# A change to a kernel

A Trainium2 kernel in raw Bass. Each change is traced through the code before it is run; then its result is given, and at the end why.

## The inputs

The reference program's inputs, by name, type and shape:

~~~text
dense_ctx: float32 [1024, 16]
ids: int32 [1024, 39]
tbl_0: float32 [125000, 16]
tbl_1: float32 [1000, 16]
tbl_2: float32 [1250, 16]
tbl_3: float32 [1000, 16]
tbl_4: float32 [1000, 16]
tbl_5: float32 [1000, 16]
tbl_6: float32 [125000, 16]
tbl_7: float32 [1000, 16]
tbl_8: float32 [125000, 16]
tbl_9: float32 [1250, 16]
tbl_10: float32 [12500, 16]
tbl_11: float32 [1000, 16]
tbl_12: float32 [12500, 16]
tbl_13: float32 [125000, 16]
tbl_14: float32 [125000, 16]
tbl_15: float32 [1250, 16]
tbl_16: float32 [1000, 16]
tbl_17: float32 [12500, 16]
tbl_18: float32 [1250, 16]
tbl_19: float32 [12500, 16]
tbl_20: float32 [12500, 16]
tbl_21: float32 [1000, 16]
tbl_22: float32 [1000, 16]
tbl_23: float32 [1250, 16]
tbl_24: float32 [1000, 16]
tbl_25: float32 [1000, 16]
tbl_26: float32 [1000, 16]
tbl_27: float32 [1000, 16]
tbl_28: float32 [1000, 16]
tbl_29: float32 [12500, 16]
tbl_30: float32 [125000, 16]
tbl_31: float32 [1000, 16]
tbl_32: float32 [125000, 16]
tbl_33: float32 [125000, 16]
tbl_34: float32 [1000, 16]
tbl_35: float32 [12500, 16]
tbl_36: float32 [1250, 16]
tbl_37: float32 [125000, 16]
tbl_38: float32 [125000, 16]
W_top1: float32 [272, 512]
b_top1: float32 [512]
W_top2: float32 [512, 256]
b_top2: float32 [256]
W_top3: float32 [256, 1]
L0_rec_w0: float32 [39, 39, 128]
L0_rec_w1: float32 [39, 64, 128]
L0_rec_w2: float32 [39, 64, 128]
L0_rec_b0: float32 [128]
L0_rec_b1: float32 [128]
L0_rec_b2: float32 [128]
~~~

## The kernel

This version passes the check below.

~~~python
from contextlib import ExitStack
import concourse.bass as bass
from concourse import mybir
P = 128
F32 = mybir.dt.float32
I32 = mybir.dt.int32
ALU = mybir.AluOpType
ACT = mybir.ActivationFunctionType
AX = mybir.AxisListType
BATCH, FIELDS, DIM = 1024, 39, 16
SIZE = 128
HALF = SIZE // 2
DENSE, TOP1, TOP2 = 16, 512, 256
BT = P
NBT = BATCH // BT
DT = 4
COLS = DT * BT
TPB = DIM // DT
TILES = NBT * TPB
DELTAS = FIELDS // 2 + 1
REP0 = 3
ROWS0 = REP0 * FIELDS
CH0 = -(-DELTAS // REP0)
LAST0 = (DELTAS - REP0 * (CH0 - 1)) * FIELDS
R, C = 8, 16
NI = -(-FIELDS // R)
NJ = HALF // C
CHK = NI * NJ
PER_STEP = CH0 + 2 * CHK
RING = 6
T_SLOTS = 4
A_SLOTS = 4
def layers_of(step):
    return [(layer, step - layer) for layer in range(3) if 0 <= step - layer < TILES]
def count_of(layer):
    return CH0 if layer == 0 else CHK
def slot_of(layer, c):
    return (c + (0, CH0, CH0 + CHK)[layer]) % RING
def number_products():
    first, back, last, n = {}, {}, {}, 0
    for step in range(TILES + 2):
        for layer, _ in layers_of(step):
            first[step, layer] = n
            for c in range(count_of(layer)):
                s = slot_of(layer, c)
                back[step, layer, c] = n - last[s] if s in last else None
                last[s] = n
                n += 1
    return first, back
FIRST, BACK = number_products()
def known(i):
    return type(i) is int
def tile_exists(i, j, lag):
    return not known(i) or 0 <= TPB * i + j - lag < TILES
def product_number(i, j, layer, c=0):
    if known(i):
        return FIRST[TPB * i + j, layer] + c
    return (i - 1) * (TPB * PER_STEP) + (FIRST[TPB + j, layer] + c)
def product_back(i, j, layer, c):
    return BACK[(TPB * i + j if known(i) else TPB + j), layer, c]
for _s in range(TPB, TPB * (NBT - 1)):
    for _l in range(3):
        assert FIRST[_s, _l] == FIRST[TPB + _s % TPB, _l] + (_s // TPB - 1) * TPB * PER_STEP
        for _c in range(count_of(_l)):
            assert BACK[_s, _l, _c] == BACK[TPB + _s % TPB, _l, _c]
def turn(i, j, lag, slots):
    return i * (TPB // slots) + (j - lag) // slots
def build(nc, tables, ids, ident, w0a, w0b, w1, w2, biases, dense_t, wt1, wt1d, wt2, wt3, out):
    ctx = ExitStack()
    with ctx:
        def sb(name, shape, dt=F32):
            return ctx.enter_context(nc.sbuf_tensor(name, shape, dt))
        def pb(name, shape):
            return ctx.enter_context(nc.psum_tensor(name, shape, F32))
        def sem(name):
            return ctx.enter_context(nc.semaphore(name))
        id_sb = sb("id_sb", [P, P])
        w0_sb = sb("w0_sb", [ROWS0, CH0, SIZE])
        w0b_sb = sb("w0b_sb", [ROWS0, CH0, SIZE])
        w1_sb = sb("w1_sb", [P, CHK, SIZE])
        w2_sb = sb("w2_sb", [P, CHK, SIZE])
        bias_sb = sb("bias_sb", [P, 9])
        dense_sb = sb("dense_sb", [DENSE, BATCH])
        wt1_sb = sb("wt1_sb", [P, 2, TOP1])
        wt1d_sb = sb("wt1d_sb", [DENSE, TOP1])
        wt2_sb = sb("wt2_sb", [P, TOP1 // P, TOP2])
        wt3_sb = sb("wt3_sb", [P, TOP2 // P])
        idx = sb("idx", [P, FIELDS], I32)
        gathered = sb("gathered", [P, FIELDS, DIM])
        emb = sb("emb", [P, DIM, ROWS0])
        x0 = sb("x0", [ROWS0, T_SLOTS, COLS])
        x0_rot = sb("x0_rot", [ROWS0, 2, CH0, COLS])
        x0_spread = sb("x0_spread", [P, A_SLOTS, NI, COLS])
        x1 = sb("x1", [HALF, 2, COLS])
        x2 = sb("x2", [P, 2, COLS])
        x1_spread = sb("x1_spread", [P, 2, NJ, COLS])
        x2_spread = sb("x2_spread", [P, 2, NJ, COLS])
        prod = sb("prod", [P, RING, COLS])
        direct = sb("direct", [P, 4, COLS])
        direct2 = sb("direct2", [P, 2, COLS])
        part = sb("part", [P, 2, BT, TPB])
        pooled = sb("pooled", [P, 2, BT])
        h1 = sb("h1", [P, TOP1 // P, BT])
        h2 = sb("h2", [P, TOP2 // P, BT])
        y = sb("y", [1, BATCH])
        z = [pb(f"z{layer}", [SIZE, COLS]) for layer in range(3)]
        turned = pb("turned", [P, 2, COLS])
        h1_ps = pb("h1_ps", [P, TOP1 // P, BT])
        h2_ps = pb("h2_ps", [P, TOP2 // P, BT])
        y_ps = pb("y_ps", [1, COLS])
        w0_landed = sem("w0_landed")
        w_landed = sem("w_landed")
        bias_landed = sem("bias_landed")
        id_landed = sem("id_landed")
        top_landed = sem("top_landed")
        w0_summed = sem("w0_summed")
        idx_landed = sem("idx_landed")
        rows_free = sem("rows_free")
        ids_there = sem("ids_there")
        rows_gathered = sem("rows_gathered")
        emb_ready = sem("emb_ready")
        tile_turned = sem("tile_turned")
        x0_ready = sem("x0_ready")
        rot_landed = [sem(f"rot_landed{s}") for s in range(2)]
        spread_landed = [sem(f"spread_landed{s}") for s in range(A_SLOTS)]
        x1_spread_landed = [sem(f"x1_spread_landed{s}") for s in range(2)]
        x2_spread_landed = [sem(f"x2_spread_landed{s}") for s in range(2)]
        x0_saved = sem("x0_saved")
        x1_saved = sem("x1_saved")
        x2_saved = sem("x2_saved")
        product_made = sem("product_made")
        product_used = sem("product_used")
        z_done = [sem(f"z{layer}_done") for layer in range(3)]
        x1_ready = sem("x1_ready")
        x2_ready = sem("x2_ready")
        direct_ready = [sem(f"direct{layer}_ready") for layer in range(3)]
        direct_summed = sem("direct_summed")
        direct2_summed = sem("direct2_summed")
        pooled_ready = sem("pooled_ready")
        h1_done = sem("h1_done")
        h1_ready = sem("h1_ready")
        h2_done = sem("h2_done")
        h2_ready = sem("h2_ready")
        y_done = sem("y_done")
        y_ready = sem("y_ready")
        out_written = sem("out_written")
        x0_dram = nc.dram_tensor("x0_dram", (T_SLOTS, 2 * FIELDS, COLS), F32, kind="Internal")
        x1_dram = nc.dram_tensor("x1_dram", (2, HALF, COLS), F32, kind="Internal")
        x2_dram = nc.dram_tensor("x2_dram", (2, HALF, COLS), F32, kind="Internal")
        block = ctx.enter_context(nc.Block())
        @block.sync
        def _(sp):
            sp.dma_start(id_sb[:], ident).then_inc(id_landed, 16)
            sp.dma_start(bias_sb[:], biases).then_inc(bias_landed, 16)
            sp.dma_start(w0_sb[:], w0a).then_inc(w0_landed, 16)
            sp.dma_start(w0b_sb[:], w0b).then_inc(w0_landed, 16)
            sp.dma_start(w1_sb[:], w1).then_inc(w_landed, 16)
            sp.dma_start(w2_sb[:], w2).then_inc(w_landed, 16)
            for dst, src in ((dense_sb, dense_t), (wt1_sb, wt1), (wt1d_sb, wt1d), (wt2_sb, wt2), (wt3_sb, wt3)):
                sp.dma_start(dst[:], src).then_inc(top_landed, 16)
            def save_x0(i, j, lag):
                slot = (j - lag) % T_SLOTS
                sp.wait_ge(x0_ready, TPB * i + j - lag + 1)
                sp.dma_start(x0_dram[slot], x0[0:2 * FIELDS, slot, :]).then_inc(x0_saved, 16)
            def rotate_x0(i, j, lag):
                slot, r_slot = (j - lag) % T_SLOTS, (j - lag) % 2
                sp.wait_ge(x0_saved, 16 * (TPB * i + j - lag + 1))
                for r in range(REP0):
                    chunks = CH0 if r < LAST0 // FIELDS else CH0 - 1
                    src = bass.AP(x0_dram, (slot * 2 * FIELDS + r) * COLS,
                                  [[COLS, FIELDS], [REP0 * COLS, chunks], [1, COLS]])
                    sp.dma_start(x0_rot[r * FIELDS:(r + 1) * FIELDS, r_slot, 0:chunks, :],
                                 src).then_inc(rot_landed[r_slot], 16)
            def spread_x0(i, j, lag):
                slot = (j - lag) % T_SLOTS
                src = bass.AP(x0_dram, slot * 2 * FIELDS * COLS, [[0, C], [NI * COLS, R], [1, NI * COLS]])
                sp.dma_start(x0_spread[:, slot, :, :].rearrange("p i n -> p (i n)"),
                             src).then_inc(spread_landed[slot], 16)
            def save_half(i, j, lag, x, ready, dram, saved):
                slot = (j - lag) % 2
                sp.wait_ge(ready, TPB * i + j - lag + 1)
                sp.dma_start(dram[slot], x[:, slot, :]).then_inc(saved, 16)
            def spread_half(i, j, lag, dram, saved, spread, landed):
                slot = (j - lag) % 2
                sp.wait_ge(saved, 16 * (TPB * i + j - lag + 1))
                src = bass.AP(dram, slot * HALF * COLS, [[NJ * COLS, C], [0, R], [1, NJ * COLS]])
                sp.dma_start(spread[:, slot, :, :].rearrange("p j n -> p (j n)"),
                             src).then_inc(landed[slot], 16)
            def step(i, j):
                if tile_exists(i, j, -1):
                    save_x0(i, j, -1)
                if tile_exists(i, j, 0):
                    save_half(i, j, 0, x1, x1_ready, x1_dram, x1_saved)
                if tile_exists(i, j, -1):
                    rotate_x0(i, j, -1)
                if tile_exists(i, j, 0):
                    spread_half(i, j, 0, x1_dram, x1_saved, x1_spread, x1_spread_landed)
                if tile_exists(i, j, -1):
                    spread_x0(i, j, -1)
                if tile_exists(i, j, 1):
                    save_half(i, j, 1, x2[HALF:P], x2_ready, x2_dram, x2_saved)
                    spread_half(i, j, 1, x2_dram, x2_saved, x2_spread, x2_spread_landed)
            save_x0(0, 0, 0)
            rotate_x0(0, 0, 0)
            spread_x0(0, 0, 0)
            for j in range(TPB):
                step(0, j)
            with sp.Fori(1, NBT - 1) as i:
                for j in range(TPB):
                    step(i, j)
            for j in range(TPB + 1):
                step(NBT - 1, j)
            sp.wait_ge(y_ready, NBT)
            sp.dma_start(out.rearrange("b o -> o b"), y[:]).then_inc(out_written, 16)
            sp.wait_ge(out_written, 16)
        @block.gpsimd
        def _(pool):
            def gather(b):
                if not known(b) or b > 0:
                    pool.wait_ge(emb_ready, REP0 * b)
                    pool.sem_inc(rows_free, 1)
                pool.dma_start(idx[:], ids[b]).then_inc(idx_landed, 16)
                pool.wait_ge(idx_landed, 16 * (b + 1))
                pool.sem_inc(ids_there, 1)
                for f in range(FIELDS):
                    pool.indirect_dma_start(gathered[:, f, :], None, tables[f],
                                            bass.IndirectOffsetOnAxis(idx[:, f:f + 1], 0)
                                            ).then_inc(rows_gathered, 16)
            gather(0)
            with pool.Fori(1, NBT) as b:
                gather(b)
        @block.tensor
        def _(pe):
            def turn_tile(i, j, lag):
                q, bank = (j - lag) % TPB, (j - lag) % 2
                pe.wait_ge(emb_ready, REP0 * (turn(i, j, lag, TPB) + 1))
                if tile_exists(i, j, lag + 2):
                    pe.wait_ge(x0_ready, TPB * i + j - lag - 1)
                for d in range(DT):
                    mm = nc.tensor.transpose(turned[0:ROWS0, bank, d * BT:(d + 1) * BT],
                                             emb[:, q * DT + d, :], id_sb[:])
                mm.then_inc(tile_turned, 1)
            def interact(i, j, layer):
                t = TPB * i + j - layer
                if tile_exists(i, j, layer + 1):
                    pe.wait_ge(direct_ready[layer], t)
                    if layer < 2:
                        pe.wait_ge((x1_ready, x2_ready)[layer], t)
                for c in range(count_of(layer)):
                    rows, w = P, (w0_sb, w1_sb, w2_sb)[layer]
                    if layer == 0:
                        rows = ROWS0 if c < CH0 - 1 else LAST0
                    pe.wait_ge(product_made, product_number(i, j, layer, c) + 1)
                    mm = nc.tensor.matmul(z[layer][:], w[0:rows, c, :], prod[0:rows, slot_of(layer, c), :],
                                          start=(c == 0), stop=(c == count_of(layer) - 1))
                    mm.then_inc(product_used, 1)
                pe.wait_ge(product_used, product_number(i, j, layer, count_of(layer)))
                pe.sem_inc(z_done[layer], 1)
            def top1(b):
                pe.wait_ge(pooled_ready, 2 * (b + 1))
                if not known(b) or b > 0:
                    pe.wait_ge(h1_ready, 4 * b)
                for m in range(TOP1 // P):
                    for k in range(2):
                        nc.tensor.matmul(h1_ps[:, m, :], wt1_sb[:, k, m * P:(m + 1) * P], pooled[:, k, :],
                                         start=(k == 0), stop=False)
                    mm = nc.tensor.matmul(h1_ps[:, m, :], wt1d_sb[:, m * P:(m + 1) * P],
                                          dense_sb[:, bass.ds(b * BT, BT)], start=False, stop=True)
                mm.then_inc(h1_done, 1)
            def top2(b):
                pe.wait_ge(h1_ready, 4 * (b + 1))
                if not known(b) or b > 0:
                    pe.wait_ge(h2_ready, 2 * b)
                for m in range(TOP2 // P):
                    for k in range(TOP1 // P):
                        mm = nc.tensor.matmul(h2_ps[:, m, :], wt2_sb[:, k, m * P:(m + 1) * P], h1[:, k, :],
                                              start=(k == 0), stop=(k == TOP1 // P - 1))
                mm.then_inc(h2_done, 1)
            def top3(b):
                pe.wait_ge(h2_ready, 2 * (b + 1))
                if not known(b) or b > 0:
                    pe.wait_ge(y_ready, b)
                for k in range(TOP2 // P):
                    mm = nc.tensor.matmul(y_ps[:, 0:BT], wt3_sb[:, k:k + 1], h2[:, k, :],
                                          start=(k == 0), stop=(k == TOP2 // P - 1))
                mm.then_inc(y_done, 1)
            def step(i, j):
                top = (not known(i) or i > 0)
                if tile_exists(i, j, 0):
                    interact(i, j, 0)
                if tile_exists(i, j, -2):
                    turn_tile(i, j, -2)
                if top and j == 3:
                    top3(i - 1)
                if tile_exists(i, j, 1):
                    interact(i, j, 1)
                if top and j == 2:
                    top1(i - 1)
                if tile_exists(i, j, 2):
                    interact(i, j, 2)
                if top and j == 2:
                    top2(i - 1)
            pe.wait_ge(id_landed, 16)
            turn_tile(0, 0, 0)
            turn_tile(0, 1, 0)
            pe.wait_ge(w0_summed, 1)
            pe.wait_ge(w_landed, 32)
            pe.wait_ge(top_landed, 80)
            for j in range(TPB):
                step(0, j)
            with pe.Fori(1, NBT - 1) as i:
                for j in range(TPB):
                    step(i, j)
            for j in range(TPB + 2):
                if j < TPB:
                    step(NBT - 1, j)
                elif j == TPB:
                    interact(NBT - 1, j, 1)
                    interact(NBT - 1, j, 2)
                else:
                    interact(NBT - 1, j, 2)
            top1(NBT - 1)
            top2(NBT - 1)
            top3(NBT - 1)
        @block.vector
        def _(dve):
            def products(i, j, layer):
                lag = layer
                if layer == 0:
                    dve.wait_ge(rot_landed[j % 2], 16 * REP0 * (turn(i, j, 0, 2) + 1))
                else:
                    a = (j - lag) % A_SLOTS
                    dve.wait_ge(spread_landed[a], 16 * (turn(i, j, lag, A_SLOTS) + 1))
                    b = (j - lag) % 2
                    landed = (x1_spread_landed, x2_spread_landed)[layer - 1][b]
                    dve.wait_ge(landed, 16 * (turn(i, j, lag, 2) + 1))
                for c in range(count_of(layer)):
                    back = product_back(i, j, layer, c)
                    if back is not None:
                        dve.wait_ge(product_used, product_number(i, j, layer, c) - back + 1)
                    if layer == 0:
                        rows = ROWS0 if c < CH0 - 1 else LAST0
                        left, right = x0[0:rows, j % T_SLOTS, :], x0_rot[0:rows, j % 2, c, :]
                    else:
                        rows = P
                        spread = (x1_spread, x2_spread)[layer - 1]
                        left, right = x0_spread[:, a, c // NJ, :], spread[:, b, c % NJ, :]
                    nc.vector.tensor_tensor(prod[0:rows, slot_of(layer, c), :], left, right,
                                            ALU.mult).then_inc(product_made, 1)
            def sum_direct(i, j):
                t = TPB * i + j - 2
                dve.wait_ge(direct_ready[0], t + 1)
                dve.wait_ge(direct_ready[1], t + 1)
                nc.vector.tensor_reduce(part[:, 0, :, (j - 2) % TPB],
                                        direct[:, (j - 2) % 4, :].rearrange("p (d b) -> p b d", d=DT),
                                        AX.X, ALU.add).then_inc(direct_summed, 1)
            def sum_direct2(i, j):
                t = TPB * i + j - 3
                dve.wait_ge(direct_ready[2], t + 1)
                nc.vector.tensor_reduce(part[:, 1, :, (j - 3) % TPB],
                                        direct2[:, (j - 3) % 2, :].rearrange("p (d b) -> p b d", d=DT),
                                        AX.X, ALU.add).then_inc(direct2_summed, 1)
            def pool_batch_tile(b, layer01):
                if layer01:
                    dve.wait_ge(direct_summed, TPB * (b + 1))
                else:
                    dve.wait_ge(direct2_summed, TPB * (b + 1))
                if not known(b) or b > 0:
                    dve.wait_ge(h1_done, b)
                k = 0 if layer01 else 1
                nc.vector.tensor_reduce(pooled[:, k, :], part[:, k, :, :],
                                        AX.X, ALU.add).then_inc(pooled_ready, 1)
            def step(i, j):
                top = (not known(i) or i > 0)
                if tile_exists(i, j, 0):
                    products(i, j, 0)
                if tile_exists(i, j, 2):
                    sum_direct(i, j)
                    if j == 1 and top:
                        pool_batch_tile(i - 1, True)
                if tile_exists(i, j, 3):
                    sum_direct2(i, j)
                    if j == 2 and top:
                        pool_batch_tile(i - 1, False)
                if tile_exists(i, j, 1):
                    products(i, j, 1)
                if tile_exists(i, j, 2):
                    products(i, j, 2)
            dve.wait_ge(w0_landed, 32)
            nc.vector.tensor_tensor(w0_sb[:], w0_sb[:], w0b_sb[:], ALU.add).then_inc(w0_summed, 1)
            for j in range(TPB):
                step(0, j)
            with dve.Fori(1, NBT - 1) as i:
                for j in range(TPB):
                    step(i, j)
            for j in range(TPB):
                step(NBT - 1, j)
            last = NBT - 1
            sum_direct(last, 4)
            sum_direct2(last, 4)
            products(last, 4, 1)
            products(last, 4, 2)
            sum_direct(last, 5)
            pool_batch_tile(last, True)
            sum_direct2(last, 5)
            products(last, 5, 2)
            sum_direct2(last, 6)
            pool_batch_tile(last, False)
        @block.scalar
        def _(act):
            def leave(i, j, layer):
                t, jt = TPB * i + j - layer, j - layer
                act.wait_ge(z_done[layer], t + 1)
                zl, b = z[layer], bias_sb[:, layer:layer + 1]
                if layer == 2:
                    nc.scalar.activation(direct2[:, jt % 2, :], zl[:], ACT.Relu,
                                         bias=b).then_inc(direct_ready[2], 1)
                    return
                on = slice(0, HALF) if layer == 0 else slice(HALF, P)
                stay = slice(HALF, P) if layer == 0 else slice(0, HALF)
                x, ready = ((x1, x1_ready), (x2, x2_ready))[layer]
                nc.scalar.activation(x[on, jt % 2, :], zl[on, :], ACT.Relu,
                                     bias=b[on, :]).then_inc(ready, 1)
                nc.scalar.activation(direct[stay, jt % 4, :], zl[stay, :], ACT.Relu,
                                     bias=b[stay, :]).then_inc(direct_ready[layer], 1)
            def order_rows(b):
                act.wait_ge(rows_gathered, 16 * FIELDS * (b + 1))
                if not known(b) or b > 0:
                    act.wait_ge(tile_turned, TPB * b)
                for r in range(REP0):
                    nc.scalar.copy(emb[:, :, r * FIELDS:(r + 1) * FIELDS],
                                   gathered[:].rearrange("p f d -> p d f")).then_inc(emb_ready, 1)
            def take_x0(i, j, lag):
                t = TPB * i + j - lag
                act.wait_ge(tile_turned, t + 1)
                nc.scalar.copy(x0[:, (j - lag) % T_SLOTS, :],
                               turned[0:ROWS0, (j - lag) % 2, :]).then_inc(x0_ready, 1)
            def relu_top(b, src, dst, chunks, done, ready, col, read, reads):
                act.wait_ge(done, b + 1)
                if not known(b) or b > 0:
                    act.wait_ge(read, reads * b)
                for m in range(chunks):
                    nc.scalar.activation(dst[:, m, :], src[:, m, :], ACT.Relu,
                                         bias=bias_sb[:, col + m:col + m + 1]).then_inc(ready, 1)
            def relu_top1(b):
                relu_top(b, h1_ps, h1, TOP1 // P, h1_done, h1_ready, 3, h2_done, 1)
            def relu_top2(b):
                relu_top(b, h2_ps, h2, TOP2 // P, h2_done, h2_ready, 3 + TOP1 // P, y_done, 1)
            def take_y(b):
                act.wait_ge(y_done, b + 1)
                nc.scalar.copy(y[:, bass.ds(b * BT, BT)], y_ps[:, 0:BT]).then_inc(y_ready, 1)
            def step(i, j):
                top = (not known(i) or i > 0)
                if tile_exists(i, j, 0):
                    leave(i, j, 0)
                if tile_exists(i, j, -2):
                    take_x0(i, j, -2)
                if j == 1 and (not known(i) or i < NBT - 1):
                    order_rows(i + 1)
                if top and j == 3:
                    take_y(i - 1)
                if tile_exists(i, j, 1):
                    leave(i, j, 1)
                if top and j == 2:
                    relu_top1(i - 1)
                if tile_exists(i, j, 2):
                    leave(i, j, 2)
                if top and j == 2:
                    relu_top2(i - 1)
            act.wait_ge(bias_landed, 16)
            order_rows(0)
            take_x0(0, 0, 0)
            take_x0(0, 1, 0)
            for j in range(TPB):
                step(0, j)
            with act.Fori(1, NBT - 1) as i:
                for j in range(TPB):
                    step(i, j)
            last = NBT - 1
            for j in range(TPB):
                step(last, j)
            leave(last, 4, 1)
            leave(last, 4, 2)
            leave(last, 5, 2)
            relu_top1(last)
            relu_top2(last)
            take_y(last)
def kernel(**inputs):
    import numpy as np
    import concourse.bacc as bacc
    from concourse.bass_utils import run_bass_kernel_spmd
    given = {k: np.asarray(v) for k, v in inputs.items()}
    w0 = given["L0_rec_w0"]
    w0a = np.zeros((ROWS0, CH0, SIZE), w0.dtype)
    w0b = np.zeros((ROWS0, CH0, SIZE), w0.dtype)
    h = np.arange(FIELDS)
    for delta in range(DELTAS):
        rows, c = slice(delta % REP0 * FIELDS, (delta % REP0 + 1) * FIELDS), delta // REP0
        w0a[rows, c] = w0[h, (h + delta) % FIELDS]
        if delta:
            w0b[rows, c] = w0[(h + delta) % FIELDS, h]
    def spread_weights(w):
        padded = np.zeros((R * NI, HALF, SIZE), w.dtype)
        padded[:FIELDS] = w
        return padded.reshape(R, NI, C, NJ, SIZE).transpose(2, 0, 1, 3, 4).reshape(P, CHK, SIZE)
    def swap(w, axis):
        return np.concatenate([w.take(range(HALF, SIZE), axis), w.take(range(HALF), axis)], axis)
    def columns(v):
        return v.reshape(-1, P).T
    t1 = given["W_top1"]
    arrays = {
        "ids": given["ids"].reshape(NBT, BT, FIELDS),
        "ident": np.eye(P, dtype=np.float32),
        "w0a": w0a,
        "w0b": w0b,
        "w1": spread_weights(swap(given["L0_rec_w1"], 2)),
        "w2": spread_weights(given["L0_rec_w2"]),
        "biases": np.concatenate([columns(v) for v in (given["L0_rec_b0"], swap(given["L0_rec_b1"], 0),
                                                       given["L0_rec_b2"], given["b_top1"], given["b_top2"])], 1),
        "dense_t": given["dense_ctx"].T,
        "wt1": np.stack([np.concatenate([t1[HALF:2 * HALF], t1[:HALF]]), t1[P:2 * P]], 1),
        "wt1d": t1[2 * P:],
        "wt2": given["W_top2"].reshape(TOP1 // P, P, TOP2).transpose(1, 0, 2),
        "wt3": given["W_top3"].reshape(TOP2 // P, P).T,
    }
    for f in range(FIELDS):
        arrays[f"tbl_{f}"] = given[f"tbl_{f}"]
    arrays = {k: np.ascontiguousarray(v) for k, v in arrays.items()}
    nc = bacc.Bacc("TRN2", target_bir_lowering=False, num_devices=1)
    aps = {k: nc.dram_tensor(k, v.shape, mybir.dt.from_np(v.dtype), kind="ExternalInput").ap()
           for k, v in arrays.items()}
    out = nc.dram_tensor("out", (BATCH, 1), F32, kind="ExternalOutput").ap()
    tables = [aps.pop(f"tbl_{f}") for f in range(FIELDS)]
    build(nc, tables, out=out, **aps)
    r = run_bass_kernel_spmd(nc, [arrays], core_ids=[0])
    return r.results[0]["out"]
~~~

## The check

Each version is built for the chip and then run in the instruction-level simulator with its race detector on. The run must end, and the outputs must be finite and agree with the reference within bounds. A version can fail by a data race, a semaphore race, a deadlock, NaN or inf, wrong values, a read of memory that it has not written, or a refusal by the build. The simulator fills memory that was never written with NaN and refuses most reads of bytes that still belong to an earlier tile.

## Change 1, to the kernel above

~~~diff
--- before.py
+++ after.py
@@ -3,6 +3,7 @@
 from concourse import mybir
 P = 128
 F32 = mybir.dt.float32
+F32R = mybir.dt.float32r
 I32 = mybir.dt.int32
 ALU = mybir.AluOpType
 ACT = mybir.ActivationFunctionType
@@ -21,51 +22,70 @@
 REP0 = 3
 ROWS0 = REP0 * FIELDS
 CH0 = -(-DELTAS // REP0)
-LAST0 = (DELTAS - REP0 * (CH0 - 1)) * FIELDS
 R, C = 8, 16
 NI = -(-FIELDS // R)
 NJ = HALF // C
 CHK = NI * NJ
-PER_STEP = CH0 + 2 * CHK
-RING = 6
+PAIR = 2
+GROUPS = (-(-CH0 // PAIR), CHK // PAIR, CHK // PAIR)
+PLACE0 = (0, GROUPS[0], GROUPS[0] + GROUPS[1])
+PER_STEP = sum(GROUPS)
+SPLIT = (1, 3, 6, 8)
+NSPLIT = len(SPLIT)
+LO_LAG = 2
+RING = 4
+PARTS = 2
 T_SLOTS = 4
 A_SLOTS = 4
+assert PER_STEP % RING == 0 and NSPLIT % PARTS == 0 and CHK % PAIR == 0 and NJ % PAIR == 0
+WHOLE_CHUNKS = [c for c in range(CHK) if c // PAIR not in SPLIT]
+SPLIT_CHUNKS = [c for c in range(CHK) if c // PAIR in SPLIT]
+def chunks_of(layer, g):
+    return range(PAIR * g, min(PAIR * g + PAIR, CH0 if layer == 0 else CHK))
+def is_split(layer, g):
+    return layer > 0 and g in SPLIT
+def slot_of(layer, g):
+    return (PLACE0[layer] + g) % RING
 def layers_of(step):
     return [(layer, step - layer) for layer in range(3) if 0 <= step - layer < TILES]
-def count_of(layer):
-    return CH0 if layer == 0 else CHK
-def slot_of(layer, c):
-    return (c + (0, CH0, CH0 + CHK)[layer]) % RING
-def number_products():
-    first, back, last, n = {}, {}, {}, 0
+def number_groups():
+    t = {k: {} for k in ("number", "split", "whole_held", "split_held", "part_held")}
+    slots, parts, n = {}, [], 0
     for step in range(TILES + 2):
         for layer, _ in layers_of(step):
-            first[step, layer] = n
-            for c in range(count_of(layer)):
-                s = slot_of(layer, c)
-                back[step, layer, c] = n - last[s] if s in last else None
-                last[s] = n
+            for g in range(GROUPS[layer]):
+                at, slot = (step, layer, g), slot_of(layer, g)
+                t["number"][at], t["split"][at] = n, len(parts)
+                if slot in slots:
+                    kind, number = slots[slot]
+                    t[kind][at] = number
+                slots[slot] = ("whole_held", n)
+                if is_split(layer, g):
+                    if len(parts) >= PARTS:
+                        t["part_held"][at] = parts[-PARTS]
+                    slots[slot] = ("split_held", len(parts))
+                    parts.append(n)
                 n += 1
-    return first, back
-FIRST, BACK = number_products()
+    return t
+TABLE = number_groups()
+GROWTH = {k: TPB * (2 * NSPLIT if k in ("split", "split_held") else PER_STEP) for k in TABLE}
+for _k in TABLE:
+    for _s, _l, _g in TABLE["number"]:
+        if 2 * TPB <= _s < TPB * (NBT - 1):
+            _now, _then = TABLE[_k].get((_s, _l, _g)), TABLE[_k].get((_s - TPB, _l, _g))
+            assert _now == (None if _then is None else _then + GROWTH[_k])
 def known(i):
     return type(i) is int
 def tile_exists(i, j, lag):
     return not known(i) or 0 <= TPB * i + j - lag < TILES
-def product_number(i, j, layer, c=0):
+def look_up(table, i, j, layer, g=0):
     if known(i):
-        return FIRST[TPB * i + j, layer] + c
-    return (i - 1) * (TPB * PER_STEP) + (FIRST[TPB + j, layer] + c)
-def product_back(i, j, layer, c):
-    return BACK[(TPB * i + j if known(i) else TPB + j), layer, c]
-for _s in range(TPB, TPB * (NBT - 1)):
-    for _l in range(3):
-        assert FIRST[_s, _l] == FIRST[TPB + _s % TPB, _l] + (_s // TPB - 1) * TPB * PER_STEP
-        for _c in range(count_of(_l)):
-            assert BACK[_s, _l, _c] == BACK[TPB + _s % TPB, _l, _c]
+        return TABLE[table].get((TPB * i + j, layer, g))
+    first = TABLE[table].get((TPB + j, layer, g))
+    return None if first is None else (i - 1) * GROWTH[table] + first
 def turn(i, j, lag, slots):
     return i * (TPB // slots) + (j - lag) // slots
-def build(nc, tables, ids, ident, w0a, w0b, w1, w2, biases, dense_t, wt1, wt1d, wt2, wt3, out):
+def build(nc, tables, ids, ident, w0a, w0b, w1, w2, w1s, w2s, biases, dense_t, wt1, wt1d, wt2, wt3, out):
     ctx = ExitStack()
     with ctx:
         def sb(name, shape, dt=F32):
@@ -76,9 +96,10 @@
             return ctx.enter_context(nc.semaphore(name))
         id_sb = sb("id_sb", [P, P])
         w0_sb = sb("w0_sb", [ROWS0, CH0, SIZE])
-        w0b_sb = sb("w0b_sb", [ROWS0, CH0, SIZE])
-        w1_sb = sb("w1_sb", [P, CHK, SIZE])
-        w2_sb = sb("w2_sb", [P, CHK, SIZE])
+        w1_sb = sb("w1_sb", [P, len(WHOLE_CHUNKS), SIZE])
+        w2_sb = sb("w2_sb", [P, len(WHOLE_CHUNKS), SIZE])
+        w_hi = sb("w_hi", [P, 2, len(SPLIT_CHUNKS), SIZE], F32R)
+        w_lo = sb("w_lo", [P, 2, len(SPLIT_CHUNKS), SIZE], F32R)
         bias_sb = sb("bias_sb", [P, 9])
         dense_sb = sb("dense_sb", [DENSE, BATCH])
         wt1_sb = sb("wt1_sb", [P, 2, TOP1])
@@ -89,13 +110,19 @@
         gathered = sb("gathered", [P, FIELDS, DIM])
         emb = sb("emb", [P, DIM, ROWS0])
         x0 = sb("x0", [ROWS0, T_SLOTS, COLS])
-        x0_rot = sb("x0_rot", [ROWS0, 2, CH0, COLS])
+        x0_rot = sb("x0_rot", [ROWS0, CH0, COLS])
         x0_spread = sb("x0_spread", [P, A_SLOTS, NI, COLS])
-        x1 = sb("x1", [HALF, 2, COLS])
-        x2 = sb("x2", [P, 2, COLS])
-        x1_spread = sb("x1_spread", [P, 2, NJ, COLS])
+        x1 = sb("x1", [HALF, COLS])
+        x2 = sb("x2", [P, COLS])
+        x1_spread = sb("x1_spread", [P, NJ, COLS])
         x2_spread = sb("x2_spread", [P, 2, NJ, COLS])
-        prod = sb("prod", [P, RING, COLS])
+        prod = sb("prod", [P, RING, PAIR, COLS])
+        hi = sb("hi", [P, PARTS, PAIR, COLS], F32R)
+        lo = sb("lo", [P, PARTS, PAIR, COLS], F32R)
+        flat = prod[:].rearrange("p r c n -> p (r c n)")
+        n_split = len(SPLIT_CHUNKS) * SIZE
+        stage = flat[:, 0:2 * n_split].rearrange("p (l c n) -> p l c n", l=2, n=SIZE)
+        w0b_sb = flat[0:ROWS0, 2 * n_split:2 * n_split + CH0 * SIZE].rearrange("p (c n) -> p c n", n=SIZE)
         direct = sb("direct", [P, 4, COLS])
         direct2 = sb("direct2", [P, 2, COLS])
         part = sb("part", [P, 2, BT, TPB])
@@ -113,7 +140,10 @@
         bias_landed = sem("bias_landed")
         id_landed = sem("id_landed")
         top_landed = sem("top_landed")
+        stage_landed = sem("stage_landed")
+        hi_weights = sem("hi_weights")
         w0_summed = sem("w0_summed")
+        lo_weights = sem("lo_weights")
         idx_landed = sem("idx_landed")
         rows_free = sem("rows_free")
         ids_there = sem("ids_there")
@@ -121,15 +151,17 @@
         emb_ready = sem("emb_ready")
         tile_turned = sem("tile_turned")
         x0_ready = sem("x0_ready")
-        rot_landed = [sem(f"rot_landed{s}") for s in range(2)]
+        rot_landed = sem("rot_landed")
         spread_landed = [sem(f"spread_landed{s}") for s in range(A_SLOTS)]
-        x1_spread_landed = [sem(f"x1_spread_landed{s}") for s in range(2)]
+        x1_spread_landed = sem("x1_spread_landed")
         x2_spread_landed = [sem(f"x2_spread_landed{s}") for s in range(2)]
         x0_saved = sem("x0_saved")
         x1_saved = sem("x1_saved")
         x2_saved = sem("x2_saved")
-        product_made = sem("product_made")
-        product_used = sem("product_used")
+        group_made = sem("group_made")
+        hi_made = sem("hi_made")
+        lo_made = sem("lo_made")
+        group_used = sem("group_used")
         z_done = [sem(f"z{layer}_done") for layer in range(3)]
         x1_ready = sem("x1_ready")
         x2_ready = sem("x2_ready")
@@ -153,7 +185,9 @@
             sp.dma_start(id_sb[:], ident).then_inc(id_landed, 16)
             sp.dma_start(bias_sb[:], biases).then_inc(bias_landed, 16)
             sp.dma_start(w0_sb[:], w0a).then_inc(w0_landed, 16)
-            sp.dma_start(w0b_sb[:], w0b).then_inc(w0_landed, 16)
+            sp.dma_start(w0b_sb, w0b).then_inc(w0_landed, 16)
+            sp.dma_start(stage[:, 0], w1s).then_inc(stage_landed, 16)
+            sp.dma_start(stage[:, 1], w2s).then_inc(stage_landed, 16)
             sp.dma_start(w1_sb[:], w1).then_inc(w_landed, 16)
             sp.dma_start(w2_sb[:], w2).then_inc(w_landed, 16)
             for dst, src in ((dense_sb, dense_t), (wt1_sb, wt1), (wt1d_sb, wt1d), (wt2_sb, wt2), (wt3_sb, wt3)):
@@ -163,43 +197,39 @@
                 sp.wait_ge(x0_ready, TPB * i + j - lag + 1)
                 sp.dma_start(x0_dram[slot], x0[0:2 * FIELDS, slot, :]).then_inc(x0_saved, 16)
             def rotate_x0(i, j, lag):
-                slot, r_slot = (j - lag) % T_SLOTS, (j - lag) % 2
+                slot = (j - lag) % T_SLOTS
                 sp.wait_ge(x0_saved, 16 * (TPB * i + j - lag + 1))
                 for r in range(REP0):
-                    chunks = CH0 if r < LAST0 // FIELDS else CH0 - 1
                     src = bass.AP(x0_dram, (slot * 2 * FIELDS + r) * COLS,
-                                  [[COLS, FIELDS], [REP0 * COLS, chunks], [1, COLS]])
-                    sp.dma_start(x0_rot[r * FIELDS:(r + 1) * FIELDS, r_slot, 0:chunks, :],
-                                 src).then_inc(rot_landed[r_slot], 16)
+                                  [[COLS, FIELDS], [REP0 * COLS, CH0], [1, COLS]])
+                    sp.dma_start(x0_rot[r * FIELDS:(r + 1) * FIELDS, :, :], src).then_inc(rot_landed, 16)
             def spread_x0(i, j, lag):
                 slot = (j - lag) % T_SLOTS
                 src = bass.AP(x0_dram, slot * 2 * FIELDS * COLS, [[0, C], [NI * COLS, R], [1, NI * COLS]])
                 sp.dma_start(x0_spread[:, slot, :, :].rearrange("p i n -> p (i n)"),
                              src).then_inc(spread_landed[slot], 16)
             def save_half(i, j, lag, x, ready, dram, saved):
-                slot = (j - lag) % 2
                 sp.wait_ge(ready, TPB * i + j - lag + 1)
-                sp.dma_start(dram[slot], x[:, slot, :]).then_inc(saved, 16)
+                sp.dma_start(dram[(j - lag) % 2], x).then_inc(saved, 16)
             def spread_half(i, j, lag, dram, saved, spread, landed):
-                slot = (j - lag) % 2
                 sp.wait_ge(saved, 16 * (TPB * i + j - lag + 1))
-                src = bass.AP(dram, slot * HALF * COLS, [[NJ * COLS, C], [0, R], [1, NJ * COLS]])
-                sp.dma_start(spread[:, slot, :, :].rearrange("p j n -> p (j n)"),
-                             src).then_inc(landed[slot], 16)
+                src = bass.AP(dram, (j - lag) % 2 * HALF * COLS, [[NJ * COLS, C], [0, R], [1, NJ * COLS]])
+                sp.dma_start(spread.rearrange("p j n -> p (j n)"), src).then_inc(landed, 16)
             def step(i, j):
                 if tile_exists(i, j, -1):
                     save_x0(i, j, -1)
                 if tile_exists(i, j, 0):
-                    save_half(i, j, 0, x1, x1_ready, x1_dram, x1_saved)
+                    save_half(i, j, 0, x1[:], x1_ready, x1_dram, x1_saved)
                 if tile_exists(i, j, -1):
                     rotate_x0(i, j, -1)
-                if tile_exists(i, j, 0):
-                    spread_half(i, j, 0, x1_dram, x1_saved, x1_spread, x1_spread_landed)
-                if tile_exists(i, j, -1):
                     spread_x0(i, j, -1)
                 if tile_exists(i, j, 1):
                     save_half(i, j, 1, x2[HALF:P], x2_ready, x2_dram, x2_saved)
-                    spread_half(i, j, 1, x2_dram, x2_saved, x2_spread, x2_spread_landed)
+                if tile_exists(i, j, 0):
+                    spread_half(i, j, 0, x1_dram, x1_saved, x1_spread, x1_spread_landed)
+                if tile_exists(i, j, 1):
+                    spread_half(i, j, 1, x2_dram, x2_saved, x2_spread[:, (j - 1) % 2],
+                                x2_spread_landed[(j - 1) % 2])
             save_x0(0, 0, 0)
             rotate_x0(0, 0, 0)
             spread_x0(0, 0, 0)
@@ -246,15 +276,30 @@
                     pe.wait_ge(direct_ready[layer], t)
                     if layer < 2:
                         pe.wait_ge((x1_ready, x2_ready)[layer], t)
-                for c in range(count_of(layer)):
-                    rows, w = P, (w0_sb, w1_sb, w2_sb)[layer]
-                    if layer == 0:
-                        rows = ROWS0 if c < CH0 - 1 else LAST0
-                    pe.wait_ge(product_made, product_number(i, j, layer, c) + 1)
-                    mm = nc.tensor.matmul(z[layer][:], w[0:rows, c, :], prod[0:rows, slot_of(layer, c), :],
-                                          start=(c == 0), stop=(c == count_of(layer) - 1))
-                    mm.then_inc(product_used, 1)
-                pe.wait_ge(product_used, product_number(i, j, layer, count_of(layer)))
+                w, rows = (w0_sb, w1_sb, w2_sb)[layer], ROWS0 if layer == 0 else P
+                for g in range(GROUPS[layer]):
+                    if is_split(layer, g):
+                        part = SPLIT.index(g) % PARTS
+                        for c in chunks_of(layer, g):
+                            k, n = c % PAIR, SPLIT_CHUNKS.index(c)
+                            if k == 0:
+                                pe.wait_ge(hi_made, look_up("split", i, j, layer, g) + 1)
+                            nc.tensor.matmul(z[layer][:], w_lo[:, layer - 1, n, :], hi[:, part, k, :],
+                                             start=False, stop=False)
+                            nc.tensor.matmul(z[layer][:], w_hi[:, layer - 1, n, :], hi[:, part, k, :],
+                                             start=False, stop=False)
+                            if k == 0:
+                                pe.wait_ge(lo_made, look_up("split", i, j, layer, g) + 1)
+                            mm = nc.tensor.matmul(z[layer][:], w_hi[:, layer - 1, n, :], lo[:, part, k, :],
+                                                  start=False, stop=False)
+                    else:
+                        pe.wait_ge(group_made, look_up("number", i, j, layer, g) + 1)
+                        for c in chunks_of(layer, g):
+                            n = c if layer == 0 else WHOLE_CHUNKS.index(c)
+                            mm = nc.tensor.matmul(z[layer][:], w[0:rows, n, :], prod[0:rows, slot_of(layer, g), c % PAIR, :],
+                                                  start=(c == 0), stop=(g == GROUPS[layer] - 1 and c == chunks_of(layer, g)[-1]))
+                    mm.then_inc(group_used, 1)
+                pe.wait_ge(group_used, look_up("number", i, j, layer) + GROUPS[layer])
                 pe.sem_inc(z_done[layer], 1)
             def top1(b):
                 pe.wait_ge(pooled_ready, 2 * (b + 1))
@@ -290,10 +335,10 @@
                     interact(i, j, 0)
                 if tile_exists(i, j, -2):
                     turn_tile(i, j, -2)
+                if tile_exists(i, j, 1):
+                    interact(i, j, 1)
                 if top and j == 3:
                     top3(i - 1)
-                if tile_exists(i, j, 1):
-                    interact(i, j, 1)
                 if top and j == 2:
                     top1(i - 1)
                 if tile_exists(i, j, 2):
@@ -304,6 +349,7 @@
             turn_tile(0, 0, 0)
             turn_tile(0, 1, 0)
             pe.wait_ge(w0_summed, 1)
+            pe.wait_ge(lo_weights, 1)
             pe.wait_ge(w_landed, 32)
             pe.wait_ge(top_landed, 80)
             for j in range(TPB):
@@ -324,29 +370,44 @@
             top3(NBT - 1)
         @block.vector
         def _(dve):
+            def lo_part(i, j, layer, g):
+                part = SPLIT.index(g) % PARTS
+                dve.wait_ge(hi_made, look_up("split", i, j, layer, g) + 1)
+                nc.vector.tensor_tensor(lo[:, part], prod[:, slot_of(layer, g)], hi[:, part],
+                                        ALU.subtract).then_inc(lo_made, 1)
             def products(i, j, layer):
                 lag = layer
                 if layer == 0:
-                    dve.wait_ge(rot_landed[j % 2], 16 * REP0 * (turn(i, j, 0, 2) + 1))
+                    dve.wait_ge(rot_landed, 16 * REP0 * (TPB * i + j + 1))
                 else:
                     a = (j - lag) % A_SLOTS
                     dve.wait_ge(spread_landed[a], 16 * (turn(i, j, lag, A_SLOTS) + 1))
-                    b = (j - lag) % 2
-                    landed = (x1_spread_landed, x2_spread_landed)[layer - 1][b]
-                    dve.wait_ge(landed, 16 * (turn(i, j, lag, 2) + 1))
-                for c in range(count_of(layer)):
-                    back = product_back(i, j, layer, c)
-                    if back is not None:
-                        dve.wait_ge(product_used, product_number(i, j, layer, c) - back + 1)
+                    if layer == 1:
+                        dve.wait_ge(x1_spread_landed, 16 * (TPB * i + j - lag + 1))
+                        spread = x1_spread
+                    else:
+                        dve.wait_ge(x2_spread_landed[(j - lag) % 2], 16 * (turn(i, j, lag, 2) + 1))
+                        spread = x2_spread[:, (j - lag) % 2]
+                for g in range(GROUPS[layer]):
+                    whole, split = look_up("whole_held", i, j, layer, g), look_up("split_held", i, j, layer, g)
+                    if whole is not None:
+                        dve.wait_ge(group_used, whole + 1)
+                    if split is not None:
+                        dve.wait_ge(lo_made, split + 1)
+                    c0, n = chunks_of(layer, g)[0], len(chunks_of(layer, g))
                     if layer == 0:
-                        rows = ROWS0 if c < CH0 - 1 else LAST0
-                        left, right = x0[0:rows, j % T_SLOTS, :], x0_rot[0:rows, j % 2, c, :]
+                        rows = ROWS0
+                        left, right = x0[:, j % T_SLOTS:j % T_SLOTS + 1, :], x0_rot[:, c0:c0 + n, :]
                     else:
                         rows = P
-                        spread = (x1_spread, x2_spread)[layer - 1]
-                        left, right = x0_spread[:, a, c // NJ, :], spread[:, b, c % NJ, :]
-                    nc.vector.tensor_tensor(prod[0:rows, slot_of(layer, c), :], left, right,
-                                            ALU.mult).then_inc(product_made, 1)
+                        left, right = x0_spread[:, a, c0 // NJ:c0 // NJ + 1, :], spread[:, c0 % NJ:c0 % NJ + n, :]
+                    nc.vector.tensor_tensor(prod[0:rows, slot_of(layer, g), 0:n, :],
+                                            left.to_broadcast([rows, n, COLS]), right,
+                                            ALU.mult).then_inc(group_made, 1)
+                    if is_split(layer, g - LO_LAG):
+                        lo_part(i, j, layer, g - LO_LAG)
+                    if layer == 1 and g == 4:
+                        sums(i, j)
             def sum_direct(i, j):
                 t = TPB * i + j - 2
                 dve.wait_ge(direct_ready[0], t + 1)
@@ -370,10 +431,8 @@
                 k = 0 if layer01 else 1
                 nc.vector.tensor_reduce(pooled[:, k, :], part[:, k, :, :],
                                         AX.X, ALU.add).then_inc(pooled_ready, 1)
-            def step(i, j):
-                top = (not known(i) or i > 0)
-                if tile_exists(i, j, 0):
-                    products(i, j, 0)
+            def sums(i, j):
+                top = not known(i) or i > 0
                 if tile_exists(i, j, 2):
                     sum_direct(i, j)
                     if j == 1 and top:
@@ -382,12 +441,15 @@
                     sum_direct2(i, j)
                     if j == 2 and top:
                         pool_batch_tile(i - 1, False)
-                if tile_exists(i, j, 1):
-                    products(i, j, 1)
-                if tile_exists(i, j, 2):
-                    products(i, j, 2)
+            def step(i, j):
+                for layer in range(3):
+                    if tile_exists(i, j, layer):
+                        products(i, j, layer)
             dve.wait_ge(w0_landed, 32)
-            nc.vector.tensor_tensor(w0_sb[:], w0_sb[:], w0b_sb[:], ALU.add).then_inc(w0_summed, 1)
+            nc.vector.tensor_tensor(w0_sb[:], w0_sb[:], w0b_sb, ALU.add).then_inc(w0_summed, 1)
+            dve.wait_ge(hi_weights, 1)
+            nc.vector.tensor_tensor(w_lo[:], stage, w_hi[:], ALU.subtract).then_inc(lo_weights, 1)
+            dve.wait_ge(lo_weights, 1)
             for j in range(TPB):
                 step(0, j)
             with dve.Fori(1, NBT - 1) as i:
@@ -396,18 +458,22 @@
             for j in range(TPB):
                 step(NBT - 1, j)
             last = NBT - 1
-            sum_direct(last, 4)
-            sum_direct2(last, 4)
-            products(last, 4, 1)
-            products(last, 4, 2)
-            sum_direct(last, 5)
+            step(last, TPB)
+            sum_direct(last, TPB + 1)
+            sum_direct2(last, TPB)
+            step(last, TPB + 1)
             pool_batch_tile(last, True)
-            sum_direct2(last, 5)
-            products(last, 5, 2)
-            sum_direct2(last, 6)
+            sum_direct2(last, TPB + 1)
+            sum_direct2(last, TPB + 2)
             pool_batch_tile(last, False)
         @block.scalar
         def _(act):
+            def hi_part(i, j, layer, g):
+                held = look_up("part_held", i, j, layer, g)
+                act.wait_ge(group_made, look_up("number", i, j, layer, g) + 1)
+                if held is not None:
+                    act.wait_ge(group_used, held + 1)
+                nc.scalar.copy(hi[:, SPLIT.index(g) % PARTS], prod[:, slot_of(layer, g)]).then_inc(hi_made, 1)
             def leave(i, j, layer):
                 t, jt = TPB * i + j - layer, j - layer
                 act.wait_ge(z_done[layer], t + 1)
@@ -418,8 +484,10 @@
                     return
                 on = slice(0, HALF) if layer == 0 else slice(HALF, P)
                 stay = slice(HALF, P) if layer == 0 else slice(0, HALF)
-                x, ready = ((x1, x1_ready), (x2, x2_ready))[layer]
-                nc.scalar.activation(x[on, jt % 2, :], zl[on, :], ACT.Relu,
+                x, ready, saved = ((x1, x1_ready, x1_saved), (x2, x2_ready, x2_saved))[layer]
+                if tile_exists(i, j, layer + 1):
+                    act.wait_ge(saved, 16 * t)
+                nc.scalar.activation(x[on, :], zl[on, :], ACT.Relu,
                                      bias=b[on, :]).then_inc(ready, 1)
                 nc.scalar.activation(direct[stay, jt % 4, :], zl[stay, :], ACT.Relu,
                                      bias=b[stay, :]).then_inc(direct_ready[layer], 1)
@@ -450,23 +518,33 @@
                 act.wait_ge(y_done, b + 1)
                 nc.scalar.copy(y[:, bass.ds(b * BT, BT)], y_ps[:, 0:BT]).then_inc(y_ready, 1)
             def step(i, j):
-                top = (not known(i) or i > 0)
-                if tile_exists(i, j, 0):
-                    leave(i, j, 0)
-                if tile_exists(i, j, -2):
-                    take_x0(i, j, -2)
-                if j == 1 and (not known(i) or i < NBT - 1):
-                    order_rows(i + 1)
-                if top and j == 3:
-                    take_y(i - 1)
-                if tile_exists(i, j, 1):
-                    leave(i, j, 1)
-                if top and j == 2:
-                    relu_top1(i - 1)
-                if tile_exists(i, j, 2):
-                    leave(i, j, 2)
-                if top and j == 2:
-                    relu_top2(i - 1)
+                top = not known(i) or i > 0
+                for layer in range(3):
+                    for g in range(GROUPS[layer]):
+                        if is_split(layer, g) and tile_exists(i, j, layer):
+                            hi_part(i, j, layer, g)
+                        place = PLACE0[layer] + g
+                        if place == RING - 1:
+                            if tile_exists(i, j, 3):
+                                leave(i, j - 1, 2)
+                            if top and j == 3:
+                                relu_top2(i - 1)
+                        if place == PLACE0[1] + RING - 1:
+                            if tile_exists(i, j, 0):
+                                leave(i, j, 0)
+                            if tile_exists(i, j, -2):
+                                take_x0(i, j, -2)
+                            if j == 1 and (not known(i) or i < NBT - 1):
+                                order_rows(i + 1)
+                        if place == PLACE0[2] + RING - 1:
+                            if tile_exists(i, j, 1):
+                                leave(i, j, 1)
+                            if top and j == 2:
+                                relu_top1(i - 1)
+                            if top and j == 3:
+                                take_y(i - 1)
+            act.wait_ge(stage_landed, 32)
+            nc.scalar.copy(w_hi[:], stage).then_inc(hi_weights, 1)
             act.wait_ge(bias_landed, 16)
             order_rows(0)
             take_x0(0, 0, 0)
@@ -479,9 +557,9 @@
             last = NBT - 1
             for j in range(TPB):
                 step(last, j)
-            leave(last, 4, 1)
-            leave(last, 4, 2)
-            leave(last, 5, 2)
+            step(last, TPB)
+            step(last, TPB + 1)
+            leave(last, TPB + 1, 2)
             relu_top1(last)
             relu_top2(last)
             take_y(last)
@@ -508,13 +586,17 @@
     def columns(v):
         return v.reshape(-1, P).T
     t1 = given["W_top1"]
+    w1 = spread_weights(swap(given["L0_rec_w1"], 2))
+    w2 = spread_weights(given["L0_rec_w2"])
     arrays = {
         "ids": given["ids"].reshape(NBT, BT, FIELDS),
         "ident": np.eye(P, dtype=np.float32),
         "w0a": w0a,
         "w0b": w0b,
-        "w1": spread_weights(swap(given["L0_rec_w1"], 2)),
-        "w2": spread_weights(given["L0_rec_w2"]),
+        "w1": w1[:, WHOLE_CHUNKS],
+        "w2": w2[:, WHOLE_CHUNKS],
+        "w1s": w1[:, SPLIT_CHUNKS],
+        "w2s": w2[:, SPLIT_CHUNKS],
         "biases": np.concatenate([columns(v) for v in (given["L0_rec_b0"], swap(given["L0_rec_b1"], 0),
                                                        given["L0_rec_b2"], given["b_top1"], given["b_top2"])], 1),
         "dense_t": given["dense_ctx"].T,
~~~

### Trace

1. The hunks, in order.
- Constants: `F32R` added, `LAST0` gone; `PAIR = 2`, `GROUPS`, `PLACE0`, `SPLIT = (1, 3, 6, 8)`, `LO_LAG = 2`, `RING = 4`, `PARTS = 2`.
- Numbering: `number_groups`, `TABLE`, `GROWTH`, `look_up` replace the per-product tables.
- SBUF: `w_hi`, `w_lo`, `hi`, `lo` in float32r; `x0_rot`, `x1`, `x2`, `x1_spread` single-buffered; `stage` and `w0b_sb` become views of `prod`.
- Semaphores: `stage_landed`, `hi_weights`, `lo_weights`, `group_made`, `hi_made`, `lo_made`, `group_used`; one `rot_landed`, one `x1_spread_landed`.
- sync: rotation always takes `CH0` chunks; x2 is saved before x1 is spread.
- tensor: `interact` by groups, with three float32r matmuls per split chunk; `top3` moves after layer 1.
- vector: paired products, `lo_part`, `sums` moved inside layer 1; start-up and tail.
- scalar: `hi_part`, `saved` waits in `leave`, a step laid out by places, a new tail.
- Host: w1 and w2 divided into whole and split chunks.

2. Constants. DELTAS = 20 and CH0 = 7. GROUPS = (4, 10, 10), PLACE0 = (0, 4, 14), PER_STEP = 24. 24 % 4 = 0, 4 % 2 = 0, 20 % 2 = 0 and NJ = 4 is even, so the assert holds. The growth of `split` is 4 * 2 * 4 = 32, matching 8 splits per full step. Steps 8 to 27 are compared with steps 4 to 23, whose holders lie in full steps (3 and later), so the table asserts hold.

3. Does `LAST0` going away read unwritten rows? For r = 2 and chunk 6, source rows are 20 to 58, below the 78 saved rows. The host leaves `w0a` zero there, because `range(DELTAS)` stops at delta 19. All 117 rows of `x0_rot` are filled by three DMAs. Closed.

4. Space, in bytes per partition. id 512, w0 3584, w1 and w2 12288, w_hi and w_lo 16384, bias 36, dense 4096, wt1 4096, wt1d 2048, wt2 4096, wt3 8, idx 156, gathered 2496, emb 7488: 57288. Then x0 8192, x0_rot 14336, x0_spread 40960, x1 and x2 4096, x1_spread 8192, x2_spread 16384: 149448. Then prod 16384, hi and lo 16384, direct 8192, direct2 4096, part 4096, pooled 1024, h1 2048, h2 1024, y 4096: 206792. The Trainium skill's SBUF page leaves about 208 KiB usable, so about 6,000 bytes remain. PSUM is unchanged.

5. The aliases in `prod`. `prod` has 4096 elements per partition; `stage` takes 0 to 2047 and `w0b_sb` takes 2048 to 2943. Could a product overwrite them early? The vector queue waits `w0_landed` 32 for the sum and `hi_weights` 1 before `w_lo`, then `dve.wait_ge(lo_weights, 1)`. ScalarE's read of `stage` follows `stage_landed` 32. Closed.

6. Single `x0_rot`. At step t, sync writes tile t+1 after `save_half`'s wait for `x1_ready` t+1. That needs z0 of tile t, hence every layer-0 `group_used`, hence all reads of tile t. `rot_landed` reaches 48(t+1) before those products, so two tiles' increments do not mix. Closed.

7. Single `x1_spread`. Tile t is written at step t, where layer 1 still reads tile t-1. The preceding `save_half(i, j, 1, ...)` waits `x2_ready` t, which follows z1 of tile t-1. `x1` and `x2` are protected by `act.wait_ge(saved, 16 * t)`. Closed by those lines.

8. float32r operands. `hi` is written by a ScalarE copy and `lo` by a VectorE subtract, both into SBUF tensors declared F32R; the matmuls pair `w_hi`/`w_lo` with `hi`/`lo`, float32r on both sides. Group 0 is whole, so `start=(c == 0)` opens the bank's accumulation; group 9 is whole and carries `stop`. The broadcast `[rows, n, COLS]` of a one-slot view has matching shapes, including n = 1 for chunk 6.

9. Ring waits against `lo_part`. The first layer-1 products run at step 1, tile 0. Places are 4 to 13, and slots are place % 4. Split indices are g=1:0, g=3:1, g=6:2, g=8:3.
- g=5 (slot 1) is held by g=1 and waits `lo_made` 1. `lo_part` for g=1 was issued after product g=3. Met.
- g=7 (slot 3) is held by g=3 and waits `lo_made` 2. `lo_part` for g=3 follows product g=5. Met.
- The residual of g=6 follows product g=8, bringing `lo_made` to 3.

10. Who makes the residual of g=8? The only call is `if is_split(layer, g - LO_LAG):` followed by `lo_part(i, j, layer, g - LO_LAG)`, inside `for g in range(GROUPS[layer])`. With ten groups, g ends at 9 and `g - LO_LAG` ends at 7. The value 8 would need g = 10. At g = 0 and 1 the argument is -2 and -1, not in SPLIT, so nothing carries over from the previous layer. After the loop the function ends and `sum_direct` begins; `step` and the tail contain no other `lo_part`. Each split layer therefore gives three `lo_made` increments while the table counts four.

11. Consequence on TensorE. In `interact(0, 1, 1)`, g=8, chunk 16 has k = 0. `hi_made` 4 is reachable, since ScalarE copies all four splits. Then `pe.wait_ge(lo_made, look_up("split", i, j, layer, g) + 1)` waits for 3 + 1 = 4 with `lo_made` at 3.

12. Could a later increment release it? After layer 1, the vector queue has no layer 2 at step 1 and enters step 2, layer 0, g=0, slot 0. Places 0, 4, 8, 12 share slot 0, so the last holder is place 12, which is layer 1, g=8, recorded as `split_held` 3. The code runs `dve.wait_ge(lo_made, split + 1)`, again 4. Only this queue increments `lo_made`, and every later `lo_part` is behind that wait. VectorE waits on itself for ever, and TensorE, ScalarE and sync stall after it.

13. Is the stall reached? Step 1 layer 1 needs x1 of tile 0 spread, and `x1_ready` 1 comes from `leave(0, 0, 0)`, since ScalarE passes places 4 to 7 of step 0 without `hi_part`. At step 1, ScalarE's `order_rows(1)` at place 7 needs `tile_turned` 4, counted from 0: tiles 0 and 1 at start-up, tile 2 at step 0, tile 3 at step 1. TensorE turns tile 3 before `interact(0, 1, 1)`, with `x0_ready` 2 already met. The gather of batch tile 1 needs only `emb_ready` 3. ScalarE then reaches g=6 and g=8. Nothing blocks earlier.

14. Remaining places. `hi` reuse waits `group_used` of the split two back, and `lo` reuse follows `hi_made` after that same wait. `leave(i, j - 1, 2)` at j = 0 gives t = 4i - 3 and slots of odd parity, consistent. No race or unwritten read appears before the stall.

15. Weighing. The missing residual of group 8 is certain on every schedule and is met at step 1 to step 2, before any output. The single-buffered tensors and the aliases close. The smaller risk is a build objection to float32r or the broadcast, for which no line gives grounds. The forecast is a deadlock on `lo_made`.

Verdict before the run: it deadlocks (chance of passing: 2 in 100).

### Result

The version deadlocked.

~~~text
DeadlockException: Deadlock detected!
simulate(): machine quiescent with 27 timeline(s) still parked — deadlock:
  core 0 I-2450: parked on SemWait { wait: SyncWait { sync_type: semaphore, id: 129, ant_name: Some("lo_made"), wait_mode: sem_ge_imm, wait_value: Some(4), wait_reg: None }, receive_overhead_ns: 7 }
  core 0 I-3553: parked on SemWait { wait: SyncWait { sync_type: semaphore, id: 132, ant_name: Some("z1_done"), wait_mode: sem_ge_imm, wait_value: Some(1), wait_reg: None }, receive_overhead_ns: 8 }
  core 0 I-409: parked on SemWait { wait: SyncWait { sync_type: semaphore, id: 113, ant_name: Some("emb_ready"), wait_mode: sem_ge_reg, wait_value: None, wait_reg: Some("Pool_tmp_406") }, receive_overhead_ns: 8 }
  core 0 I-640: parked on SemWait { wait: SyncWait { sync_type: semaphore, id: 129, ant_name: Some("lo_made"), wait_mode: sem_ge_imm, wait_value: Some(4), wait_reg: None }, receive_overhead_ns: 29 }
[cut]
~~~

## Trying a fix

Step 10 found it: `lo_part` never runs for group 8, so `lo_made` stays at 3 while waits, here I-2450 and I-640, ask for 4. The loop must be drained. The vector tail's accounting slips too: `sums(last, 4)` already performs `sum_direct2(last, TPB)`, making 33 increments instead of 32.

~~~diff
--- before.py
+++ after.py
@@ -409,4 +409,7 @@
                     if layer == 1 and g == 4:
                         sums(i, j)
+                for g in range(GROUPS[layer] - LO_LAG, GROUPS[layer]):
+                    if is_split(layer, g):
+                        lo_part(i, j, layer, g)
             def sum_direct(i, j):
                 t = TPB * i + j - 2
@@ -461,5 +464,4 @@
             step(last, TPB)
             sum_direct(last, TPB + 1)
-            sum_direct2(last, TPB)
             step(last, TPB + 1)
             pool_batch_tile(last, True)
~~~

Group 8 now gets its residual after product 9, whose slot waits only for whole group 5, so every layer yields four `lo_made` increments. ScalarE's copy of group 8 waits only for group 3, already supplied. Without the repeated sum, `direct2_summed` 32 covers tile 31 before the last pooling. No space is added. The remaining risk is a fault beyond step 1, such as a race over a single buffer, that the stall hid. Chance of passing: 83 in 100.

The patched version passed the check.

The run confirms that the whole check passes; no run tested the tail hunk alone, nor was the patched version run on a chip. The patch cures the fault and gives up nothing of the change. Moving `SPLIT`'s last index to 7 would also remove the stall, since group 7's residual then follows product 9, but it would leave the repeated sum in the tail (not run). Two phrases are false: "every layer yields four" (layer 0 has no split group) and "waits only for group 3" (`hi_part` also waits for `group_made` of group 8).

## Why change 1 failed

A wait for a count is met only if that many increments are issued; the rule comes from the code. Before the change no product had a lagged second instruction, so no loop over a layer's products could end before its work was issued.

For the tail, a count guards a read only if it cannot be reached before the last write that the read needs has signalled; one extra increment ahead of that write lets `pool_batch_tile(last, False)` start early. An increment ordered after the wait, or after the increments that it counts, does no harm.

The missing instruction is real, so a chip would hang too (not run); the Trainium skill's page on debugging hangs lists unsatisfiable semaphore waits as a cause.

The trace in hindsight. Steps 10, 11 and 12 decided it and hold. The byte total of 206792 and the ring slots recount correctly.

The result settles that the build accepted the float32r operands and the broadcast.

The trace left out the repeated sum in the vector tail, which lies behind the stall. With it, the final wait of `pool_batch_tile` for `direct2_summed` 32 could pass after tile 30's sum, before tile 31's completes (that version was not run). The patched version passed with the repeat gone.

To carry over. When work is issued a fixed lag behind a loop over groups, check that every selected index plus the lag still falls inside the loop or is drained after it. Compare the increments issued per pass, and in the tail, with the number the waits assume.
